# A change to a kernel

A Trainium2 kernel in raw Bass. Each change is traced through the code before it is run; then its result is given, and at the end why.

## The inputs

The reference program's inputs, by name, type and shape:

~~~text
x: float32 [16, 128, 128]
ctx_1024: float32 [16, 128, 128]
L0_xattn_igate_w: float32 [8, 384]
L0_xattn_igate_b: float32 [8]
L0_xattn_fgate_w: float32 [8, 384]
L0_xattn_fgate_b: float32 [8]
L0_xattn_ln_scale: float32 [128]
L0_ffn_k0: bool [256, 512]
L0_ffn_k1: bool [512, 512]
L0_ffn_k2: bool [512, 128]
L0_ffn_s0: float32 []
L0_ffn_s1: float32 []
L0_ffn_s2: float32 []
~~~

## The kernel

This version passes the check below. Parts that the changes do not touch are left out, as marked.

~~~python
from contextlib import ExitStack
import concourse.bass as bass
from concourse import mybir
F32 = mybir.dt.float32
F16 = mybir.dt.float16
U8 = mybir.dt.uint8
ALU = mybir.AluOpType
ACT = mybir.ActivationFunctionType
B, S, D = 16, 128, 128
NH = 8
DH = D // NH
GB = 4
NG = B // GB
FG = 2
NF = B // FG
FFN_LAG = 3
SLOTS = B + FFN_LAG + 2
F = 512
FT = F // 128
FU = 2
FB = 3
LAST = 2 * FT // FU
VW = 32
ONE = DH
TOK = FG * S
XR = 3 * GB
LN_EPS = 1e-5
EPS = 1e-6
LOWEST = -3.0e38
DIRECT = (0, 1)
NEVER = 1e30
QK_SCALE = 1.0 / DH ** 0.5
# ... lines 33 to 35 left out
OUT_SCALE = 8.0 / (X2_SCALE * W0_SCALE * W1_SCALE)
def spread_to(n):
    return sum(i not in DIRECT for i in range(n % (2 * GB), n + 1, 2 * GB))
def masked_to(n):
    return sum(i not in DIRECT for i in range(n + 1))
def ffn_of_slot(n):
    f, r = divmod(n - FFN_LAG, FG)
    early, late = (([(f - 1, 3)], [(f, 0), (f, 1)]), ([(f - 1, LAST)], [(f, 2)]))[r]
    return tuple([(i, m) for i, m in part if 0 <= i < NF] for part in (early, late))
SUMS = [at for n in range(SLOTS) for part in ffn_of_slot(n) for at in part]
HIDDEN_SUMS = [at for at in SUMS if at[1] < LAST]
def sums_to(f, m):
    return SUMS.index((f, m)) + 1
def hidden_to(f, m):
    return HIDDEN_SUMS.index((f, m)) + 1
def xattn_ffn(nc, x, ctx_in, igate_w, igate_b, fgate_w, fgate_b, ln_scale, k0, k1, k2, s0, s1, s2, running_max, out):
    with ExitStack() as stack:
        def sb(name, shape, dt=F32):
            return stack.enter_context(nc.sbuf_tensor(name, shape, dt))
        def ps(name, shape, dt=F32):
            return stack.enter_context(nc.psum_tensor(name, shape, dt))
        def sem(name):
            return stack.enter_context(nc.semaphore(name))
# ... lines 59 to 74 left out
        w1 = sb("w1", [128, FT, F], F16)
        w2 = sb("w2", [128, FT, D], F16)
        xs = sb("xs", [128, B, D])
        cs_in = sb("cs_in", [128, B, D])
        vals = sb("vals", [128, 2, GB, NH, VW])
        xn = sb("xn", [128, 2 * GB, D])
        st_q = sb("st_q", [128, GB, 6])
        mv_q = sb("mv_q", [128, GB, 2])
        ve_q = sb("ve_q", [128, GB])
        rs_q = sb("rs_q", [128, GB])
        qcT = sb("qcT", [128, 2, GB, 2, S])
        q_heads = sb("q_heads", [128, 2, GB, NH // 2, S])
        f_min = sb("f_min", [128, S])
        f_abs = sb("f_abs", [128, S])
        f_exp = sb("f_exp", [128, S])
        f_ln = sb("f_ln", [128, S])
        cumf = sb("cumf", [128, S])
        a_row = sb("a_row", [128, S])
        max_row = sb("max_row", [128, 2, S])
        m_row = sb("m_row", [128, S])
        aT = sb("aT", [128, 2, GB, VW])
        em = sb("em", [128, 2, GB, VW])
        maxb = sb("maxb", [128, 2, GB, NH, S])
        dmat = sb("dmat", [128, 2, NH, S])
        cmat = sb("cmat", [128, 2, NH, S])
        oT = sb("oT", [128, 2, 2, S])
        den = sb("den", [128, 2, NH])
        hatt = sb("hatt", [128, 2, D])
# ... lines 103 to 108 left out
        st_x = sb("st_x", [128, 2, 6])
        mv_x = sb("mv_x", [128, 2, 2])
        ve_x = sb("ve_x", [128, 2])
        rs_x = sb("rs_x", [128, 2])
        x2 = sb("x2", [128, 2, D])
        x2T = sb("x2T", [128, 2, 2, TOK], F16)
        h1 = sb("h1", [128, FT, 2, TOK], F16)
        h2 = sb("h2", [128, FT, 2, TOK], F16)
        outb = sb("outb", [128, 2, FG, D])
        pG = ps("pG", [128, 4, S])
        pS = ps("pS", [128, NH, S])
        pO = ps("pO", [128, 4, S])
        pX = ps("pX", [128, 2, TOK])
        pF = [ps(f"pF{i}", [128, 2, TOK], F32) for i in range(FB)]
        ctx_loaded = [sem(f"ctx_loaded{g}") for g in range(NG)]
        x_loaded = [sem(f"x_loaded{g}") for g in range(NG)]
        gatew_loaded = sem("gatew_loaded")
# ... lines 126 to 144 left out
        turned_out = sem("turned_out")
# ... lines 146 to 154 left out
        heads_spread = [sem(f"heads_spread{p}") for p in range(2)]
        scores_ready = sem("scores_ready")
        exp_ready = sem("exp_ready")
# ... lines 158 to 160 left out
        c_ready = sem("c_ready")
        pv_ready = sem("pv_ready")
        oT_ready = sem("oT_ready")
        o_turned = sem("o_turned")
        o_read = sem("o_read")
# ... lines 166 to 183 left out
        def group_rows(dram, g):
            return dram[GB * g:GB * (g + 1)].rearrange("b s d -> s b d")
        def ffn_place(f, m):
            return pF[SUMS.index((f, m)) % FB][:, :]
        def direct_place(i, half):
            if i == 1 and half == 1:
                return pO[:, :]
            return pF[2 * i + half][:, :].rearrange("p a (h s) -> p (a h) s", s=S)
        def hidden(f, m, part):
            tile = FU * m % FT
            return (h1 if m < LAST // 2 else h2)[:, tile:tile + FU, part]
        def store(sp, f):
            sp.wait_ge(out_ready, f + 1)
            sp.dma_start(out[FG * f:FG * (f + 1)].rearrange("b s d -> s b d"),
                         outb[:, f % 2]).then_inc(out_stored[f % 2], 16)
        block = stack.enter_context(nc.Block())
        @block.sync
        def _(sp):
            def load_x(g):
                sp.dma_start(xs[:, GB * g:GB * (g + 1)], group_rows(x, g)).then_inc(x_loaded[g], 16)
            def load_ctx(g):
                sp.dma_start(cs_in[:, GB * g:GB * (g + 1)], group_rows(ctx_in, g)).then_inc(ctx_loaded[g], 16)
            load_x(0)
            for n, bias in enumerate((igate_b, fgate_b)):
                sp.dma_start(bias_in[:, n:n + 1], bias.rearrange("(h a) -> h a", a=1)).then_inc(gatew_loaded, 16)
            load_x(1)
            load_ctx(1)
            for k_dram, k_in in ((k0, k0_in), (k1, k1_in), (k2, k2_in)):
                sp.dma_start(k_in[:, :, :], k_dram.rearrange("(c p) n -> p c n", p=128)).then_inc(ffnw_loaded, 16)
            load_x(2)
            load_x(3)
            def spread_heads(g):
                sp.wait_ge(q_heads_cleared[g % 2], 1)
                if g >= 2:
                    sp.wait_ge(scores_ready, 2 * GB * (g - 1))
                sp.wait_ge(turned_out, 2 * (g + 1))
                for h in range(NH):
                    sp.dma_start(q_heads[DH * h:DH * (h + 1), g % 2, :, h % 4],
                                  qcT[DH * h:DH * (h + 1), g % 2, :, 0]).then_inc(heads_spread[g % 2], 16)
            for g in range(NG):
                spread_heads(g)
                p = g % 2
                sp.wait_ge(max_ready, g + 1)
                sp.dma_start(running_max[g], max_row[:, p, :]).then_inc(max_stored, 16)
                sp.wait_ge(max_stored, 16 * (g + 1))
                if g >= 2:
                    sp.wait_ge(exp_ready, GB * (g - 1))
                for j in range(GB):
                    if GB * g + j not in DIRECT:
                        sp.dma_start(maxb[:, p, j], running_max[g:g + 1, 32 * j:32 * j + NH].broadcast_to(
                            [128, NH, S])).then_inc(max_spread[p][j], 16)
                if g == 0:
                    load_ctx(2)
                    load_ctx(3)
            for f in range(NF):
                store(sp, f)
            for p in range(2):
                sp.wait_ge(out_stored[p], 16 * (NF // 2))
        @block.tensor
        def _(pe):
            def turn(g, part):
                if part == 1:
                    pe.wait_ge(ctx_loaded[g], 16)
                    if g >= 1:
                        pe.wait_ge(am_ready, g)
                else:
                    pe.wait_ge(xn_ready, GB * (g + 1))
                    pe.wait_ge(turned_out, 2 * g + 1)
                for n in range(GB * g, GB * (g + 1)):
                    last = pe.transpose(pG[:, n % GB], cs_in[:, n] if part == 1 else xn[:, n % (2 * GB)], ident[:, :])
                last.then_inc(turned, 1)
            def gates(g):
                if g == 0:
                    pe.wait_ge(gatew_ready, 1)
                pe.wait_ge(turned_out, 2 * (g + 1))
                for n in range(2):
                    for part, w in enumerate((wq, wkv)):
                        for j in range(GB):
                            last = pe.matmul(pG[32 * j:32 * j + VW, n], w[:, n, :], qcT[:, g % 2, j, part],
                                             start=(part == 0), stop=(part == 1))
                last.then_inc(gates_ready, 1)
            def turn_am(g):
                pe.wait_ge(m_ready, g + 1)
                pe.transpose(pG[:, 2], a_row[:, :], ident[:, :])
                pe.transpose(pG[:, 3], m_row[:, :], ident[:, :]).then_inc(am_turned, 1)
            def spread_max(i):
                g, j = divmod(DIRECT[i], GB)
                pe.wait_ge(max_ready, g + 1)
                for h in range(NH):
                    row = 32 * j + h
                    last = pe.matmul(direct_place(i, h // 4)[:, h % 4], ident[:, row:row + 1].broadcast_to([128, 128]),
                                     max_row[:, g % 2], start=True, stop=True)
                last.then_inc(direct_spread, 1)
            def scores(n):
                g, j = divmod(n, GB)
                if j == 0:
                    pe.wait_ge(heads_spread[g % 2], 16 * NH * (g // 2 + 1))
                for half in range(2):
                    if n >= 1:
                        pe.wait_ge(c_ready, 2 * (n - 1) + half + 1)
                    rows = slice(64 * half, 64 * (half + 1))
                    pe.matmul(pS[:, 4 * half:4 * half + 4].rearrange("p h s -> p (h s)"), qcT[rows, g % 2, j, 1],
                              q_heads[rows, g % 2, j].rearrange("p h s -> p (h s)"),
                              start=True, stop=True).then_inc(scores_ready, 1)
            def weigh(n):
                pe.wait_ge(vals_ready, n // GB + 1)
                if n == 0:
                    pe.wait_ge(direct_masked, 2 * len(DIRECT))
                else:
                    pe.wait_ge(o_read, n)
                for half in range(2):
                    pe.wait_ge(c_ready, 2 * n + half + 1)
                    for i in range(4):
                        h = 4 * half + i
                        last = pe.matmul(pO[32 * i:32 * i + VW, half], vals[:, n // GB % 2, n % GB, h],
                                         cmat[:, n % 2, h], start=True, stop=True)
                last.then_inc(pv_ready, 1)
            def turn_o(n):
                pe.wait_ge(oT_ready, n + 1)
                for half in range(2):
                    last = pe.transpose(pO[:, 2 + half], oT[:, n % 2, half], ident[:, :])
                last.then_inc(o_turned, 1)
            def turn_x2(n):
                f, j = divmod(n, FG)
                if j == 0 and f >= 2:
                    pe.wait_ge(x2T_ready, f - 1)
                pe.wait_ge(x2_ready, n + 1)
                pe.transpose(pX[:, f % 2, S * j:S * (j + 1)], x2[:, n % 2], ident[:, :]).then_inc(x2_turned, 1)
            def ffn(f, m, units=range(FU)):
                at = SUMS.index((f, m))
                if at >= FB and units[0] == 0:
                    f_before, m_before = SUMS[at - FB]
                    if m_before == LAST:
                        pe.wait_ge(out_ready, f_before + 1)
                    else:
                        pe.wait_ge(ffn_low, hidden_to(f_before, m_before))
                bank = ffn_place(f, m)
                if m == LAST:
                    pe.wait_ge(w2_ready, 1)
                    for j in range(FG):
                        for k in range(FT):
                            if j == 0 and k % FU == 0:
                                pe.wait_ge(ffn_low, hidden_to(f, LAST // 2 + k // FU))
                            for part in range(2):
                                last = pe.matmul(bank[:, 0, D * j:D * (j + 1)], h2[:, k, part, S * j:S * (j + 1)],
                                                 w2[:, k], start=(k == 0 and part == 0),
                                                 stop=(k == FT - 1 and part == 1))
                    last.then_inc(ffn_sums, 1)
                    return
                for u in units:
                    tile = (FU * m + u) % FT
                    columns = slice(128 * tile, 128 * (tile + 1))
                    if m < LAST // 2:
                        if m == 0:
                            pe.wait_ge(w0_ready, 1)
                            pe.wait_ge(x2T_ready, f + 1)
                        for part in range(2):
                            last = pe.matmul(bank[:, u], w0[:, columns], x2T[:, f % 2, part],
                                             start=(part == 0), stop=(part == 1))
                    else:
                        pe.wait_ge(w1_ready, 1)
                        for k in range(FT):
                            if u == 0 and k % FU == 0:
                                pe.wait_ge(ffn_low, hidden_to(f, k // FU))
                            for part in range(2):
                                last = pe.matmul(bank[:, u], w1[:, k, columns], h1[:, k, part],
                                                 start=(k == 0 and part == 0), stop=(k == FT - 1 and part == 1))
                if units[-1] == FU - 1:
                    last.then_inc(ffn_sums, 1)
            def keep_busy(products):
                for _ in range(products):
                    pe.matmul(pF[FB - 1][:, 0, 0:128], ident[:, :], ident[:, :], start=True, stop=True)
# ... lines 356 to 362 left out
            for j in range(GB):
                last = pe.matmul(pF[0][32 * j:32 * j + VW, 0, 6 * NH:6 * NH + 2], ident[0:NH, 0:VW], bias_in[:, :], start=True, stop=True)
            last.then_inc(gatew_turned, 1)
            turn(0, 1)
            keep_busy(2)
# ... lines 368 to 374 left out
            scores(0)
            turn(1, 1)
            turn(1, 0)
            gates(1)
            for n in range(SLOTS):
                g, k = divmod(n, GB)
                prepare = n < B and g + 1 < NG
                early, late = ffn_of_slot(n)
                if 0 <= n - 1 < B:
                    weigh(n - 1)
                if 0 <= n - 2 < B:
                    turn_x2(n - 2)
                if prepare and k == 0 and n > 0:
                    gates(g + 1)
                if prepare and (k == 1 and g > 0 or n == 2):
                    turn_am(g + 1)
                if k == 3 and g + 2 < NG:
                    turn(g + 2, 1)
                for f, m in early:
                    if m == LAST:
                        ffn(f, m)
                    else:
                        ffn(f, m, range(FU // 2))
                if 0 < n < FFN_LAG:
                    keep_busy(4)
                if 0 <= n - 1 < B:
                    turn_o(n - 1)
                if 0 < n < B:
                    scores(n)
                if k == 3 and g + 2 < NG:
                    turn(g + 2, 0)
                for f, m in early:
                    if m < LAST:
                        ffn(f, m, range(FU // 2, FU))
                for f, m in late:
                    ffn(f, m)
        @block.scalar
        def _(act):
            own = [0]
            def step(ins):
                own[0] += 1
                ins.then_inc(act_own, 1)
                act.wait_ge(act_own, own[0])
            def turn_out(g, part):
                act.wait_ge(turned, 2 * g + 2 - part)
                if part == 1 and g >= 2:
                    act.wait_ge(scores_ready, 2 * GB * (g - 1))
                act.copy(qcT[:, g % 2, :, part], pG[:, :]).then_inc(turned_out, 1)
            def gate_logs(g):
                act.wait_ge(f_min_ready, g + 1)
                step(act.activation(f_abs[:, :], pG[:, 1], ACT.Abs, bias=gate_b[:, 1:2]))
                step(act.activation(f_exp[:, :], f_abs[:, :], ACT.Exp, scale=-1.0))
                act.activation(f_ln[:, :], f_exp[:, :], ACT.Ln, bias=1.0).then_inc(f_ln_ready, 1)
            def ffn_weights_1():
                act.wait_ge(ffns_ready, 1)
                act.wait_ge(ffnw_loaded, 16 * 3)
                act.activation(w1[:, :, :], k1_in[:, :, :], ACT.Identity, bias=s_work[:, 6:7],
                               scale=s_work[:, 5:6]).then_inc(w1_ready, 1)
            def ffn_weights_0_2():
                for part in range(2):
                    act.activation(w0_part[:, part], k0_in[:, part], ACT.Copy, scale=s_work[:, 4:5]).then_inc(w0_parts, 1)
                act.activation(w2[:, :, :], k2_in[:, :, :], ACT.Copy, bias=-1.0, scale=2.0).then_inc(w2_ready, 1)
            def gate_out(g):
                act.wait_ge(am_turned, g + 1)
                if g >= 2:
                    act.wait_ge(o_read, GB * (g - 1))
                act.copy(aT[:, g % 2].rearrange("p j h -> p (j h)"), pG[:, 2])
                e = em[:, g % 2].rearrange("p j h -> p (j h)")
                step(act.activation(e, pG[:, 3], ACT.Exp, scale=-1.0))
                act.activation(e, e, ACT.Copy, bias=EPS).then_inc(am_ready, 1)
            def decay(n, heads):
                if n >= B:
                    return
                g, j = divmod(n, GB)
                if heads[0] == 0:
                    act.wait_ge(am_ready, g + 1)
                    if n not in DIRECT:
                        act.wait_ge(masked, masked_to(n))
                    if n >= 2:
                        act.wait_ge(c_ready, 2 * (n - 1))
                for h in heads:
                    if n in DIRECT and h % (NH // 2) == 0:
                        act.wait_ge(direct_masked, 2 * DIRECT.index(n) + 2 * h // NH + 1)
                    last = act.activation(dmat[:, n % 2, h], maxb[:, g % 2, j, h], ACT.Exp,
                                          bias=aT[:, g % 2, j, h:h + 1], scale=-1.0)
                if heads[-1] == NH - 1:
                    last.then_inc(exp_ready, 1)
            def take_o(n):
                act.wait_ge(pv_ready, n + 1)
                if n >= 2:
                    act.wait_ge(o_turned, n - 1)
                act.copy(oT[:, n % 2], pO[:, 0:2]).then_inc(oT_ready, 1)
            def x2T_take_high(f):
                act.wait_ge(x2_turned, FG * (f + 1))
                if f >= 2:
                    act.wait_ge(ffn_sums, sums_to(f - 2, LAST // 2 - 1))
                act.copy(x2T[:, f % 2, 0], pX[:, f % 2]).then_inc(x2T_high, 1)
            def high(f, m):
                if m == LAST:
                    return
                act.wait_ge(ffn_sums, sums_to(f, m))
                act.activation(hidden(f, m, 0), ffn_place(f, m), ACT.Relu).then_inc(ffn_high, 1)
# ... lines 477 to 489 left out
            gate_out(0)
            decay(0, range(NH))
            turn_out(1, 1)
            turn_out(1, 0)
            for n in range(SLOTS):
                g, k = divmod(n, GB)
                prepare = n < B and g + 1 < NG
                for f, m in ffn_of_slot(n - 1)[1]:
                    high(f, m)
                if 0 <= n - 1 < B:
                    take_o(n - 1)
                if (n - FFN_LAG) % FG == 0 and 0 <= n - FFN_LAG < B:
                    x2T_take_high((n - FFN_LAG) // FG)
                if prepare and k == 0 and n > 0:
                    gate_logs(g + 1)
                if prepare and k == 1 and g > 0 or n == 2:
                    gate_out(g + 1)
                if k == 3 and g + 2 < NG:
                    turn_out(g + 2, 1)
                decay(n + 1, range(NH // 2))
                if k == 3 and g + 2 < NG:
                    turn_out(g + 2, 0)
                decay(n + 1, range(NH // 2, 3 * NH // 4))
                for f, m in ffn_of_slot(n)[0]:
                    high(f, m)
                decay(n + 1, range(3 * NH // 4, NH))
                if n == 0:
                    gate_logs(1)
        @block.vector
        def _(dve):
            own = [0]
            def mark(ins):
                own[0] += 1
                ins.then_inc(dve_own, 1)
                return own[0]
            def step(ins):
                dve.wait_ge(dve_own, mark(ins))
            def q_statistics(n):
                if n >= B:
                    return None
                if n % GB == 0:
                    dve.wait_ge(x_loaded[n // GB], 16)
                return mark(dve.bn_stats(st_q[:, n % GB], xs[:, n]))
            def q_moments(n, stats):
                if n >= B:
                    return
                dve.wait_ge(dve_own, stats)
                if n >= GB:
                    dve.wait_ge(q_rstd, n - GB + 1)
                dve.bn_aggr(mv_q[:, n % GB], st_q[:, n % GB]).then_inc(q_stats, 1)
            def norm_q(n):
                if n >= B:
                    return
                dve.wait_ge(q_rstd, n + 1)
                dve.wait_ge(q_stats, n + 1)
                if n >= 2 * GB and n % GB == 0:
                    dve.wait_ge(turned, 2 * (n // GB - 1))
                dve.tensor_scalar(xn[:, n % (2 * GB)], xs[:, n], mv_q[:, n % GB, 0:1], rs_q[:, n % GB:n % GB + 1],
                                  ALU.subtract, ALU.mult).then_inc(xn_ready, 1)
            def forget_min(g):
                dve.wait_ge(gates_ready, g + 1)
                dve.tensor_scalar(f_min[:, :], pG[:, 1], gate_b[:, 1:2], 0.0, ALU.add, ALU.min).then_inc(f_min_ready, 1)
            def gate_scans(g):
                dve.wait_ge(f_ln_ready, g + 1)
                dve.wait_ge(f_min_ready, g + 1)
                step(dve.tensor_tensor_scan(cumf[:, :], f_min[:, :], f_ln[:, :], 0.0, ALU.add, ALU.subtract))
                if g >= 1:
                    dve.wait_ge(am_turned, g)
                step(dve.scalar_tensor_tensor(out=a_row[:, :], in0=pG[:, 0], scalar=gate_b[:, 0:1], in1=cumf[:, :],
                                              op0=ALU.add, op1=ALU.subtract))
                if g >= 2:
                    dve.wait_ge(max_stored, 16 * (g - 1))
                dve.tensor_tensor_scan(max_row[:, g % 2], a_row[:, :], a_row[:, :], LOWEST,
                                       ALU.max, ALU.max).then_inc(max_ready, 1)
                dve.wait_ge(max_ready, g + 1)
                dve.tensor_tensor(m_row[:, :], cumf[:, :], max_row[:, g % 2], ALU.add).then_inc(m_ready, 1)
            def direct_mask(i):
                g, j = divmod(DIRECT[i], GB)
                dve.wait_ge(direct_spread, i + 1)
                dve.wait_ge(consts_ready, 1)
                for half in range(2):
                    dve.tensor_tensor(maxb[:, g % 2, j, 4 * half:4 * half + 4], direct_place(i, half),
                                      above[:, :].unsqueeze(1).broadcast_to([128, 4, S]), ALU.max).then_inc(direct_masked, 1)
            def make_c(n):
                dve.wait_ge(exp_ready, n + 1)
                if n >= 2:
                    dve.wait_ge(pv_ready, n - 1)
                for half in range(2):
                    part = slice(4 * half, 4 * half + 4)
                    dve.wait_ge(scores_ready, 2 * n + half + 1)
                    dve.scalar_tensor_tensor(out=cmat[:, n % 2, part].rearrange("p h s -> p (h s)"),
                                             in0=pS[:, part].rearrange("p h s -> p (h s)"), scalar=QK_SCALE,
                                             in1=dmat[:, n % 2, part].rearrange("p h s -> p (h s)"),
                                             op0=ALU.mult, op1=ALU.mult).then_inc(c_ready, 1)
            def by_head(n):
                return pO[:, 2:4].rearrange("p a (i v) -> p (a i) v", v=VW)
            def normalizer_1(n):
                dve.wait_ge(o_turned, n + 1)
                dve.wait_ge(am_ready, n // GB + 1)
                return mark(dve.scalar_tensor_tensor(out=den[:, n % 2], in0=by_head(n)[:, :, ONE], scalar=EPS,
                                                     in1=em[:, n // GB % 2, n % GB, 0:NH],
                                                     op0=ALU.subtract, op1=ALU.max, reverse0=True))
            def normalizer_2(n, before):
                dve.wait_ge(dve_own, before)
                return mark(dve.scalar_tensor_tensor(out=den[:, n % 2], in0=by_head(n)[:, :, ONE], scalar=EPS,
                                                     in1=den[:, n % 2], op0=ALU.add, op1=ALU.max))
            def normalizer_3(n, before):
                dve.wait_ge(dve_own, before)
                return mark(dve.reciprocal(den[:, n % 2], den[:, n % 2]))
            def head_out(n, before):
                dve.wait_ge(dve_own, before)
                dve.tensor_tensor(hatt[:, n % 2].rearrange("p (h d) -> p h d", d=DH), by_head(n)[:, :, 0:DH],
                                  den[:, n % 2].unsqueeze(2).broadcast_to([128, NH, DH]), ALU.mult).then_inc(o_read, 1)
            def h_statistics(n):
                dve.wait_ge(o_read, n + 1)
                return mark(dve.bn_stats(st_h[:, n % 2], hatt[:, n % 2]))
            def h_moments(n, before):
                dve.wait_ge(dve_own, before)
                dve.bn_aggr(mv_h[:, n % 2], st_h[:, n % 2]).then_inc(h_stats, 1)
            def h_centred(n):
                if n == 0:
                    dve.wait_ge(lns_loaded, 16)
                dve.wait_ge(h_stats, n + 1)
                dve.scalar_tensor_tensor(out=hsc[:, n % 2], in0=hatt[:, n % 2], scalar=mv_h[:, n % 2, 0:1],
                                         in1=lns[:, :], op0=ALU.subtract, op1=ALU.mult).then_inc(h_centre, 1)
            def residual(n):
                if not 0 <= n < B:
                    return
                if n >= XR and n % FG == 0:
                    dve.wait_ge(out_ready, (n - XR) // FG + 1)
                dve.wait_ge(h_centre, n + 1)
                dve.wait_ge(h_rstd, n + 1)
                dve.scalar_tensor_tensor(out=x1[:, n % XR], in0=hsc[:, n % 2], scalar=rs_h[:, n % 2:n % 2 + 1],
                                         in1=xs[:, n], op0=ALU.mult, op1=ALU.add).then_inc(x1_ready, 1)
            def x_statistics(n):
                dve.wait_ge(x1_ready, n + 1)
                return mark(dve.bn_stats(st_x[:, n % 2], x1[:, n % XR]))
            def x_moments(n, before):
                dve.wait_ge(dve_own, before)
                dve.bn_aggr(mv_x[:, n % 2], st_x[:, n % 2]).then_inc(x_stats, 1)
            def norm_x(n):
                if not 0 <= n < B:
                    return
                e = n % 2
                dve.wait_ge(x_rstd, n + 1)
                dve.wait_ge(x_stats, n + 1)
                if n >= 2:
                    dve.wait_ge(x2_turned, n - 1)
                dve.tensor_scalar(x2[:, e], x1[:, n % XR], mv_x[:, e, 0:1], rs_x[:, e:e + 1],
                                  ALU.subtract, ALU.mult).then_inc(x2_ready, 1)
            def take_x2T(f):
                dve.wait_ge(x2T_high, f + 1)
                dve.tensor_tensor(x2T[:, f % 2, 1], pX[:, f % 2], x2T[:, f % 2, 0], ALU.subtract).then_inc(x2T_ready, 1)
            def low(f, m):
                if m == LAST:
                    dve.wait_ge(ffn_sums, sums_to(f, m))
                    if f >= 2:
                        dve.wait_ge(out_stored[f % 2], 16 * (f // 2))
                    dve.scalar_tensor_tensor(out=outb[:, f % 2].rearrange("p j d -> p (j d)"), in0=ffn_place(f, m)[:, 0],
                                             scalar=s_work[:, 7:8],
                                             in1=x1[:, FG * f % XR:FG * f % XR + FG].rearrange("p j d -> p (j d)"),
                                             op0=ALU.mult, op1=ALU.add).then_inc(out_ready, 1)
                    return
                dve.wait_ge(ffn_high, hidden_to(f, m))
                dve.scalar_tensor_tensor(out=hidden(f, m, 1), in0=ffn_place(f, m), scalar=0.0, in1=hidden(f, m, 0),
                                         op0=ALU.max, op1=ALU.subtract).then_inc(ffn_low, 1)
            def gate_cols(part):
                return pF[0][0:D, 0, 2 * NH * part:2 * NH * (part + 1)].rearrange("p (n h) -> p n h", n=2)
# ... lines 658 to 661 left out
            def q_group(g):
                at = q_statistics(GB * g)
                for n in range(GB * g, GB * (g + 1)):
                    after = q_statistics(n + 1) if n + 1 < GB * (g + 1) else None
                    q_moments(n, at)
                    at = after
            def norm_group(g):
                for n in range(GB * g, GB * (g + 1)):
                    norm_q(n)
# ... lines 671 to 680 left out
            gate_scans(0)
            q_group(2)
            direct_mask(0)
            direct_mask(1)
            for n in range(SLOTS):
                g, k = divmod(n, GB)
                prepare = n < B and g + 1 < NG
                early, late = ffn_of_slot(n)
                behind = 0 <= n - 1 < B
                for f, m in ffn_of_slot(n - 1)[1]:
                    low(f, m)
                if (n - FFN_LAG) % FG == 0 and 0 <= n - FFN_LAG < B:
                    take_x2T((n - FFN_LAG) // FG)
                if prepare and k == 0 and n > 0:
                    forget_min(g + 1)
                if behind:
                    at = normalizer_1(n - 1)
                    at = normalizer_2(n - 1, at)
                    at = normalizer_3(n - 1, at)
                    head_out(n - 1, at)
                    h_moments(n - 1, h_statistics(n - 1))
                    h_centred(n - 1)
                if n < B:
                    make_c(n)
                if n == 0:
                    forget_min(1)
                    norm_group(2)
                    gate_scans(1)
                if prepare and k == 0 and n > 0:
                    gate_scans(g + 1)
                if behind:
                    residual(n - 1)
                    x_moments(n - 1, x_statistics(n - 1))
                if n < GB:
                    q_moments(n + 3 * GB, q_statistics(n + 3 * GB))
                for f, m in early:
                    low(f, m)
                if n in (GB + 1, GB + 2):
                    norm_q(2 * n + 2)
                    norm_q(2 * n + 3)
                norm_x(n - 1)
        @block.gpsimd
        def _(pool):
            own = [0]
            def step(ins):
                own[0] += 1
                ins.then_inc(pool_own, 1)
                pool.wait_ge(pool_own, own[0])
            def rstd(dst, var, work, scale):
                step(pool.tensor_scalar(work, var, LN_EPS, scale, ALU.add, ALU.mult))
                return pool.tensor_tensor(dst, work, minus_half[:, :], ALU.pow)
            def q_scale(n, count=1):
                if n >= B:
                    return
                e = n % GB
                pool.wait_ge(q_stats, n + count)
                if n >= GB:
                    pool.wait_ge(xn_ready, n + count - GB)
                step(pool.tensor_scalar(ve_q[:, e:e + count], mv_q[:, e:e + count, 1], LN_EPS, None, ALU.add))
                pool.tensor_tensor(rs_q[:, e:e + count], ve_q[:, e:e + count],
                                   minus_half[:, :].broadcast_to([128, count]), ALU.pow).then_inc(q_rstd, count)
            def take_values(g):
                pool.wait_ge(ctx_loaded[g], 16)
                if g >= 2:
                    pool.wait_ge(pv_ready, GB * (g - 1))
                pool.tensor_copy(vals[:, g % 2, :, :, 0:DH].rearrange("p j h d -> p (j h) d"),
                                 cs_in[:, GB * g:GB * (g + 1)].rearrange("p j (h d) -> p (j h) d", d=DH)).then_inc(vals_ready, 1)
            def mask(n):
                if n >= B:
                    return
                g, j = divmod(n, GB)
                if n in DIRECT:
                    return
                pool.wait_ge(max_spread[g % 2][j], 16 * spread_to(n))
                pool.affine_select(out=maxb[:, g % 2, j], in_=maxb[:, g % 2, j], compare_op=ALU.is_ge, fill=NEVER,
                                   base=0, pattern=[[0, NH], [1, S]], channel_multiplier=-1).then_inc(masked, 1)
            def h_scale(n):
                e = n % 2
                pool.wait_ge(h_stats, n + 1)
                if n >= 2:
                    pool.wait_ge(x1_ready, n - 1)
                rstd(rs_h[:, e:e + 1], mv_h[:, e, 1:2], ve_h[:, e:e + 1], 1.0).then_inc(h_rstd, 1)
            def x_scale(n):
                e = n % 2
                pool.wait_ge(x_stats, n + 1)
                if n >= 2:
                    pool.wait_ge(x2_ready, n - 1)
                rstd(rs_x[:, e:e + 1], mv_x[:, e, 1:2], ve_x[:, e:e + 1], X2_SCALE ** -2).then_inc(x_rstd, 1)
            def ffn_scalars():
                pool.wait_ge(ffns_loaded, 16 * 3)
                step(pool.tensor_scalar(s_work[:, 0:2], s_in[:, 0:2], 0.0, 2.0, ALU.is_ge, ALU.mult))
                step(pool.tensor_scalar(s_work[:, 0:2], s_work[:, 0:2], 1.0, None, ALU.subtract))
                step(pool.tensor_tensor(s_work[:, 2:4], s_work[:, 0:2], s_in[:, 0:2], ALU.mult))
                step(pool.tensor_scalar(s_work[:, 4:5], s_work[:, 0:1], W0_SCALE, None, ALU.mult))
                step(pool.tensor_scalar(s_work[:, 5:6], s_work[:, 1:2], 2.0 * W1_SCALE, None, ALU.mult))
                step(pool.tensor_scalar(s_work[:, 6:7], s_work[:, 1:2], -W1_SCALE, None, ALU.mult))
                step(pool.tensor_tensor(s_work[:, 7:8], s_work[:, 2:3], s_work[:, 3:4], ALU.mult))
                step(pool.tensor_tensor(s_work[:, 7:8], s_work[:, 7:8], s_in[:, 2:3], ALU.mult))
                pool.tensor_scalar(s_work[:, 7:8], s_work[:, 7:8], OUT_SCALE, None, ALU.mult).then_inc(ffns_ready, 1)
            def ffn_weights_0():
                pool.wait_ge(w0_parts, 2)
                pool.tensor_tensor(w0[:, :], w0_part[:, 0], w0_part[:, 1], ALU.subtract).then_inc(w0_ready, 1)
# ... lines 783 to 809 left out
_INS = ['x', 'ctx_1024', 'L0_xattn_igate_w', 'L0_xattn_igate_b', 'L0_xattn_fgate_w', 'L0_xattn_fgate_b',
        'L0_xattn_ln_scale', 'L0_ffn_k0', 'L0_ffn_k1', 'L0_ffn_k2', 'L0_ffn_s0', 'L0_ffn_s1', 'L0_ffn_s2']
def kernel(**inputs):
# ... lines 813 to 817 left out
    for name in _INS:
        a = np.ascontiguousarray(inputs[name])
        arrays[f"in_{name}"] = a
        args.append(nc.dram_tensor(f"in_{name}", a.shape, mybir.dt.from_np(a.dtype), kind="ExternalInput").ap())
    running_max = nc.dram_tensor("running_max", [NG, 128, S], F32, kind="Internal").ap()
    out = nc.dram_tensor("out", [B, S, D], F32, kind="ExternalOutput").ap()
# ... lines 824 to 827 left out
~~~

## The check

Each version is built for the chip and then run in the instruction-level simulator with its race detector on. The run must end, and the outputs must be finite and agree with the reference within bounds. A version can fail by a data race, a semaphore race, a deadlock, NaN or inf, wrong values, a read of memory that it has not written, or a refusal by the build. The simulator fills memory that was never written with NaN and refuses most reads of bytes that still belong to an earlier tile. The race detector takes semaphore waits and drains, with what follows from them, as order. Queue order serves between TensorE's matmuls and transposes, except in the row-tile case below; on another engine it does not order a compute instruction's write after an earlier compute instruction's read, whatever the distance. It also counts as data races, when nothing orders them, two engines on one PSUM bank and 32-partition quadrant, reads included; two matmuls from different row tiles of one tiling mode into one bank and quadrant; and two Pool instructions in which different Q7 cores both read or both write the same 16 partitions, the cores being counted from each operand's start partition. A wait on an engine's compute instruction covers its earlier compute instructions. Most reads of SBUF or PSUM bytes last written under another tensor's name are refused, padding included.

## Change 1, to the kernel above

~~~diff
--- before.py
+++ after.py
@@ -13,8 +13,8 @@
 NG = B // GB
 FG = 2
 NF = B // FG
-FFN_LAG = 3
-SLOTS = B + FFN_LAG + 2
+FFN_LAG = 4
+SLOTS = B + FFN_LAG + FG
 F = 512
 FT = F // 128
 FU = 2
@@ -40,8 +40,8 @@
     return sum(i not in DIRECT for i in range(n + 1))
 def ffn_of_slot(n):
     f, r = divmod(n - FFN_LAG, FG)
-    early, late = (([(f - 1, 3)], [(f, 0), (f, 1)]), ([(f - 1, LAST)], [(f, 2)]))[r]
-    return tuple([(i, m) for i, m in part if 0 <= i < NF] for part in (early, late))
+    parts = (([(f, 0), (f, 1)], [(f - 1, 3)], []), ([(f, 2)], [], [(f - 1, LAST)]))[r]
+    return tuple([(i, m) for i, m in part if 0 <= i < NF] for part in parts)
 SUMS = [at for n in range(SLOTS) for part in ffn_of_slot(n) for at in part]
 HIDDEN_SUMS = [at for at in SUMS if at[1] < LAST]
 def sums_to(f, m):
@@ -82,7 +82,7 @@
         mv_q = sb("mv_q", [128, GB, 2])
         ve_q = sb("ve_q", [128, GB])
         rs_q = sb("rs_q", [128, GB])
-        qcT = sb("qcT", [128, 2, GB, 2, S])
+        qcT = sb("qcT", [128, NG, GB, 2, S])
         q_heads = sb("q_heads", [128, 2, GB, NH // 2, S])
         f_min = sb("f_min", [128, S])
         f_abs = sb("f_abs", [128, S])
@@ -92,8 +92,8 @@
         a_row = sb("a_row", [128, S])
         max_row = sb("max_row", [128, 2, S])
         m_row = sb("m_row", [128, S])
-        aT = sb("aT", [128, 2, GB, VW])
-        em = sb("em", [128, 2, GB, VW])
+        aT = sb("aT", [128, NG, GB, VW])
+        em = sb("em", [128, NG, GB, VW])
         maxb = sb("maxb", [128, 2, GB, NH, S])
         dmat = sb("dmat", [128, 2, NH, S])
         cmat = sb("cmat", [128, 2, NH, S])
@@ -112,8 +112,8 @@
         rs_x = sb("rs_x", [128, 2])
         x2 = sb("x2", [128, 2, D])
         x2T = sb("x2T", [128, 2, 2, TOK], F16)
-        h1 = sb("h1", [128, FT, 2, TOK], F16)
-        h2 = sb("h2", [128, FT, 2, TOK], F16)
+        h1 = sb("h1", [128, 2, FT, 2, TOK], F16)
+        h2 = sb("h2", [128, 2, FT, 2, TOK], F16)
         outb = sb("outb", [128, 2, FG, D])
         pG = ps("pG", [128, 4, S])
         pS = ps("pS", [128, NH, S])
@@ -191,7 +191,7 @@
             return pF[2 * i + half][:, :].rearrange("p a (h s) -> p (a h) s", s=S)
         def hidden(f, m, part):
             tile = FU * m % FT
-            return (h1 if m < LAST // 2 else h2)[:, tile:tile + FU, part]
+            return (h1 if m < LAST // 2 else h2)[:, f % 2, tile:tile + FU, part]
         def store(sp, f):
             sp.wait_ge(out_ready, f + 1)
             sp.dma_start(out[FG * f:FG * (f + 1)].rearrange("b s d -> s b d"),
@@ -219,7 +219,7 @@
                 sp.wait_ge(turned_out, 2 * (g + 1))
                 for h in range(NH):
                     sp.dma_start(q_heads[DH * h:DH * (h + 1), g % 2, :, h % 4],
-                                  qcT[DH * h:DH * (h + 1), g % 2, :, 0]).then_inc(heads_spread[g % 2], 16)
+                                  qcT[DH * h:DH * (h + 1), g, :, 0]).then_inc(heads_spread[g % 2], 16)
             for g in range(NG):
                 spread_heads(g)
                 p = g % 2
@@ -259,7 +259,7 @@
                 for n in range(2):
                     for part, w in enumerate((wq, wkv)):
                         for j in range(GB):
-                            last = pe.matmul(pG[32 * j:32 * j + VW, n], w[:, n, :], qcT[:, g % 2, j, part],
+                            last = pe.matmul(pG[32 * j:32 * j + VW, n], w[:, n, :], qcT[:, g, j, part],
                                              start=(part == 0), stop=(part == 1))
                 last.then_inc(gates_ready, 1)
             def turn_am(g):
@@ -282,7 +282,7 @@
                     if n >= 1:
                         pe.wait_ge(c_ready, 2 * (n - 1) + half + 1)
                     rows = slice(64 * half, 64 * (half + 1))
-                    pe.matmul(pS[:, 4 * half:4 * half + 4].rearrange("p h s -> p (h s)"), qcT[rows, g % 2, j, 1],
+                    pe.matmul(pS[:, 4 * half:4 * half + 4].rearrange("p h s -> p (h s)"), qcT[rows, g, j, 1],
                               q_heads[rows, g % 2, j].rearrange("p h s -> p (h s)"),
                               start=True, stop=True).then_inc(scores_ready, 1)
             def weigh(n):
@@ -325,7 +325,7 @@
                             if j == 0 and k % FU == 0:
                                 pe.wait_ge(ffn_low, hidden_to(f, LAST // 2 + k // FU))
                             for part in range(2):
-                                last = pe.matmul(bank[:, 0, D * j:D * (j + 1)], h2[:, k, part, S * j:S * (j + 1)],
+                                last = pe.matmul(bank[:, 0, D * j:D * (j + 1)], h2[:, f % 2, k, part, S * j:S * (j + 1)],
                                                  w2[:, k], start=(k == 0 and part == 0),
                                                  stop=(k == FT - 1 and part == 1))
                     last.then_inc(ffn_sums, 1)
@@ -346,7 +346,7 @@
                             if u == 0 and k % FU == 0:
                                 pe.wait_ge(ffn_low, hidden_to(f, k // FU))
                             for part in range(2):
-                                last = pe.matmul(bank[:, u], w1[:, k, columns], h1[:, k, part],
+                                last = pe.matmul(bank[:, u], w1[:, k, columns], h1[:, f % 2, k, part],
                                                  start=(k == 0 and part == 0), stop=(k == FT - 1 and part == 1))
                 if units[-1] == FU - 1:
                     last.then_inc(ffn_sums, 1)
@@ -378,22 +378,21 @@
             gates(1)
             for n in range(SLOTS):
                 g, k = divmod(n, GB)
-                prepare = n < B and g + 1 < NG
-                early, late = ffn_of_slot(n)
+                first, halves, last = ffn_of_slot(n)
+                whole = [at for at in first if at[1] < LAST // 2]
+                halves = halves + [at for at in first if at[1] >= LAST // 2]
                 if 0 <= n - 1 < B:
                     weigh(n - 1)
-                if 0 <= n - 2 < B:
-                    turn_x2(n - 2)
-                if prepare and k == 0 and n > 0:
-                    gates(g + 1)
-                if prepare and (k == 1 and g > 0 or n == 2):
+                if k == 1 and g + 1 < NG:
                     turn_am(g + 1)
+                if k == 2 and g + 2 < NG:
+                    turn(g + 2, 1)
                 if k == 3 and g + 2 < NG:
-                    turn(g + 2, 1)
-                for f, m in early:
-                    if m == LAST:
-                        ffn(f, m)
-                    else:
+                    gates(g + 2)
+                for f, m in whole:
+                    ffn(f, m)
+                if n % FG != FFN_LAG % FG:
+                    for f, m in halves:
                         ffn(f, m, range(FU // 2))
                 if 0 < n < FFN_LAG:
                     keep_busy(4)
@@ -401,12 +400,16 @@
                     turn_o(n - 1)
                 if 0 < n < B:
                     scores(n)
-                if k == 3 and g + 2 < NG:
+                if k == 2 and g + 2 < NG:
                     turn(g + 2, 0)
-                for f, m in early:
-                    if m < LAST:
-                        ffn(f, m, range(FU // 2, FU))
-                for f, m in late:
+                if n % FG == FFN_LAG % FG:
+                    for f, m in halves:
+                        ffn(f, m, range(FU // 2))
+                if 0 <= n - 2 < B:
+                    turn_x2(n - 2)
+                for f, m in halves:
+                    ffn(f, m, range(FU // 2, FU))
+                for f, m in last:
                     ffn(f, m)
         @block.scalar
         def _(act):
@@ -417,9 +420,7 @@
                 act.wait_ge(act_own, own[0])
             def turn_out(g, part):
                 act.wait_ge(turned, 2 * g + 2 - part)
-                if part == 1 and g >= 2:
-                    act.wait_ge(scores_ready, 2 * GB * (g - 1))
-                act.copy(qcT[:, g % 2, :, part], pG[:, :]).then_inc(turned_out, 1)
+                act.copy(qcT[:, g, :, part], pG[:, :]).then_inc(turned_out, 1)
             def gate_logs(g):
                 act.wait_ge(f_min_ready, g + 1)
                 step(act.activation(f_abs[:, :], pG[:, 1], ACT.Abs, bias=gate_b[:, 1:2]))
@@ -436,10 +437,8 @@
                 act.activation(w2[:, :, :], k2_in[:, :, :], ACT.Copy, bias=-1.0, scale=2.0).then_inc(w2_ready, 1)
             def gate_out(g):
                 act.wait_ge(am_turned, g + 1)
-                if g >= 2:
-                    act.wait_ge(o_read, GB * (g - 1))
-                act.copy(aT[:, g % 2].rearrange("p j h -> p (j h)"), pG[:, 2])
-                e = em[:, g % 2].rearrange("p j h -> p (j h)")
+                act.copy(aT[:, g].rearrange("p j h -> p (j h)"), pG[:, 2])
+                e = em[:, g].rearrange("p j h -> p (j h)")
                 step(act.activation(e, pG[:, 3], ACT.Exp, scale=-1.0))
                 act.activation(e, e, ACT.Copy, bias=EPS).then_inc(am_ready, 1)
             def decay(n, heads):
@@ -456,7 +455,7 @@
                     if n in DIRECT and h % (NH // 2) == 0:
                         act.wait_ge(direct_masked, 2 * DIRECT.index(n) + 2 * h // NH + 1)
                     last = act.activation(dmat[:, n % 2, h], maxb[:, g % 2, j, h], ACT.Exp,
-                                          bias=aT[:, g % 2, j, h:h + 1], scale=-1.0)
+                                          bias=aT[:, g, j, h:h + 1], scale=-1.0)
                 if heads[-1] == NH - 1:
                     last.then_inc(exp_ready, 1)
             def take_o(n):
@@ -493,26 +492,29 @@
             turn_out(1, 0)
             for n in range(SLOTS):
                 g, k = divmod(n, GB)
-                prepare = n < B and g + 1 < NG
+                first = ffn_of_slot(n)[0]
                 for f, m in ffn_of_slot(n - 1)[1]:
                     high(f, m)
                 if 0 <= n - 1 < B:
                     take_o(n - 1)
-                if (n - FFN_LAG) % FG == 0 and 0 <= n - FFN_LAG < B:
-                    x2T_take_high((n - FFN_LAG) // FG)
-                if prepare and k == 0 and n > 0:
-                    gate_logs(g + 1)
-                if prepare and k == 1 and g > 0 or n == 2:
+                for f, m in first:
+                    if m < LAST // 2:
+                        high(f, m)
+                if k == 1 and g + 1 < NG:
                     gate_out(g + 1)
-                if k == 3 and g + 2 < NG:
+                if k == 2 and g + 2 < NG:
                     turn_out(g + 2, 1)
                 decay(n + 1, range(NH // 2))
+                if k == 2 and g + 2 < NG:
+                    turn_out(g + 2, 0)
                 if k == 3 and g + 2 < NG:
-                    turn_out(g + 2, 0)
-                decay(n + 1, range(NH // 2, 3 * NH // 4))
-                for f, m in ffn_of_slot(n)[0]:
-                    high(f, m)
-                decay(n + 1, range(3 * NH // 4, NH))
+                    gate_logs(g + 2)
+                decay(n + 1, range(NH // 2, NH))
+                for f, m in first:
+                    if m >= LAST // 2:
+                        high(f, m)
+                if n % FG == 1 and 0 <= n - 3 < B:
+                    x2T_take_high((n - 3) // FG)
                 if n == 0:
                     gate_logs(1)
         @block.vector
@@ -570,24 +572,24 @@
                 for half in range(2):
                     dve.tensor_tensor(maxb[:, g % 2, j, 4 * half:4 * half + 4], direct_place(i, half),
                                       above[:, :].unsqueeze(1).broadcast_to([128, 4, S]), ALU.max).then_inc(direct_masked, 1)
-            def make_c(n):
-                dve.wait_ge(exp_ready, n + 1)
-                if n >= 2:
-                    dve.wait_ge(pv_ready, n - 1)
-                for half in range(2):
-                    part = slice(4 * half, 4 * half + 4)
-                    dve.wait_ge(scores_ready, 2 * n + half + 1)
-                    dve.scalar_tensor_tensor(out=cmat[:, n % 2, part].rearrange("p h s -> p (h s)"),
-                                             in0=pS[:, part].rearrange("p h s -> p (h s)"), scalar=QK_SCALE,
-                                             in1=dmat[:, n % 2, part].rearrange("p h s -> p (h s)"),
-                                             op0=ALU.mult, op1=ALU.mult).then_inc(c_ready, 1)
+            def make_c(n, half):
+                if half == 0:
+                    dve.wait_ge(exp_ready, n + 1)
+                    if n >= 2:
+                        dve.wait_ge(pv_ready, n - 1)
+                part = slice(4 * half, 4 * half + 4)
+                dve.wait_ge(scores_ready, 2 * n + half + 1)
+                dve.scalar_tensor_tensor(out=cmat[:, n % 2, part].rearrange("p h s -> p (h s)"),
+                                         in0=pS[:, part].rearrange("p h s -> p (h s)"), scalar=QK_SCALE,
+                                         in1=dmat[:, n % 2, part].rearrange("p h s -> p (h s)"),
+                                         op0=ALU.mult, op1=ALU.mult).then_inc(c_ready, 1)
             def by_head(n):
                 return pO[:, 2:4].rearrange("p a (i v) -> p (a i) v", v=VW)
             def normalizer_1(n):
                 dve.wait_ge(o_turned, n + 1)
                 dve.wait_ge(am_ready, n // GB + 1)
                 return mark(dve.scalar_tensor_tensor(out=den[:, n % 2], in0=by_head(n)[:, :, ONE], scalar=EPS,
-                                                     in1=em[:, n // GB % 2, n % GB, 0:NH],
+                                                     in1=em[:, n // GB, n % GB, 0:NH],
                                                      op0=ALU.subtract, op1=ALU.max, reverse0=True))
             def normalizer_2(n, before):
                 dve.wait_ge(dve_own, before)
@@ -684,41 +686,54 @@
             direct_mask(1)
             for n in range(SLOTS):
                 g, k = divmod(n, GB)
-                prepare = n < B and g + 1 < NG
-                early, late = ffn_of_slot(n)
+                first = ffn_of_slot(n)[0]
                 behind = 0 <= n - 1 < B
-                for f, m in ffn_of_slot(n - 1)[1]:
-                    low(f, m)
-                if (n - FFN_LAG) % FG == 0 and 0 <= n - FFN_LAG < B:
-                    take_x2T((n - FFN_LAG) // FG)
-                if prepare and k == 0 and n > 0:
-                    forget_min(g + 1)
                 if behind:
                     at = normalizer_1(n - 1)
+                for f, m in ffn_of_slot(n - 1)[1] + ffn_of_slot(n - 1)[2]:
+                    low(f, m)
+                if behind:
                     at = normalizer_2(n - 1, at)
+                for f, m in first:
+                    if m == 0:
+                        low(f, m)
+                if behind:
                     at = normalizer_3(n - 1, at)
+                norm_x(n - 2)
+                if n < B:
+                    make_c(n, 0)
+                if behind:
                     head_out(n - 1, at)
-                    h_moments(n - 1, h_statistics(n - 1))
-                    h_centred(n - 1)
                 if n < B:
-                    make_c(n)
+                    make_c(n, 1)
                 if n == 0:
                     forget_min(1)
                     norm_group(2)
                     gate_scans(1)
-                if prepare and k == 0 and n > 0:
+                if behind:
+                    at = h_statistics(n - 1)
+                if k == 3 and g + 2 < NG:
+                    forget_min(g + 2)
+                if n % FG == 1 and 0 <= n - 3 < B:
+                    take_x2T((n - 3) // FG)
+                if behind:
+                    h_moments(n - 1, at)
+                for f, m in first:
+                    if m > 0:
+                        low(f, m)
+                if behind:
+                    h_centred(n - 1)
+                if k == 0 and 0 < g < NG - 1:
                     gate_scans(g + 1)
+                if n < GB:
+                    q_at = q_statistics(n + 3 * GB)
+                if n == GB + 1:
+                    norm_group(3)
                 if behind:
                     residual(n - 1)
                     x_moments(n - 1, x_statistics(n - 1))
                 if n < GB:
-                    q_moments(n + 3 * GB, q_statistics(n + 3 * GB))
-                for f, m in early:
-                    low(f, m)
-                if n in (GB + 1, GB + 2):
-                    norm_q(2 * n + 2)
-                    norm_q(2 * n + 3)
-                norm_x(n - 1)
+                    q_moments(n + 3 * GB, q_at)
         @block.gpsimd
         def _(pool):
             own = [0]
~~~

### Trace

1. The diff, in order.
- `FFN_LAG` goes from 3 to 4, and `SLOTS = B + FFN_LAG + FG` = 22 (it was 21).
- `ffn_of_slot` returns three lists; `SUMS`, `HIDDEN_SUMS` and the pF bank order follow.
- `qcT`, `aT`, `em` get NG group places; `h1`, `h2` get an `f % 2` place. All index uses follow.
- PE: `turn_am` in k==1, `turn` in k==2, `gates` in k==3; whole FFN sums come early, halves around `turn_o`/`scores`, `turn_x2` late, `last` at the end.
- ACT: the `scores_ready` wait in `turn_out` and the `o_read` wait in `gate_out` go; `high`, `gate_logs`, `x2T_take_high` move.
- DVE: `make_c` is split in halves; `low`, `norm_x(n - 2)`, `take_x2T`, `forget_min`, `gate_scans`, `norm_group(3)` and the statistics move.

2. Space. `qcT` grows by 8 KiB, `h1` and `h2` by 4 KiB each, `aT` and `em` by 1 KiB each, 18 KiB in all. The printed large SBUF tensors now add up to about 146 KiB, against about 208 KiB usable by the Trainium skill's SBUF page. Some allocations are left out, so the total cannot be formed, but the room is wide. PSUM is unchanged: pG 1, pS 2, pO 1, pX 1, pF 3, eight banks.

3. Order of sums. Slot 4: (0,0),(0,1). Slot 5: (0,2). Slot 6: (1,0),(1,1),(0,3). Slot 7: (1,2),(0,4). Slot 8: (2,0),(2,1),(1,3). Slot 20: (7,3). Slot 21: `divmod(17, 2)` = (8,1), so the third list is (7,4). PE issues `whole`, `halves`, `last` in this same order, so the `ffn_sums` values agree.

4. Does ACT follow `HIDDEN_SUMS`? Slot 4 takes (0,0),(0,1); slot 5 (0,2); slot 6 (1,0),(1,1); slot 7 (0,3),(1,2). The list is the same, and the last, (7,3), is taken in slot 21. The `ffn_high` counts hold.

5. DVE `low`. Slot 4 takes (0,0),(0,1); slot 5 (0,2); slot 6 (1,0),(1,1); slot 7 (0,3),(1,2); slot 8 (0,4), then (2,0),(2,1). The `LAST` sum comes only from `ffn_of_slot(n - 1)[2]`, one slot after PE forms it.

6. Does the final one get its slot? `low(6,4)` comes at n = 20, from slot 19: `divmod(15, 2)` = (7,1). `low(7,4)` needs n - 1 = 21, so n = 22. The loop is `for n in range(SLOTS)`, n = 0 to 21. At n = 21 the lists used are slot 20's (7,3) and slot 21's `first`, which is empty since f = 8 is not below NF. The loop's last statement is `q_moments(n + 3 * GB, q_at)`, followed directly by `@block.gpsimd`; no tail handles it. In the old code `LAST` was in `early`, taken in its own slot, so 21 slots were enough.

7. Consequence. `out_ready` is incremented only in `low` with `m == LAST`: f = 0 to 6, so it stops at 7. SP runs `store(sp, f)` for f in range(8), and `store(7)` does `sp.wait_ge(out_ready, 8)`. Nothing can raise it. SP never ends, whatever the schedule. The remaining places decide whether something else is met earlier.

8. pF reuse. (1,0), at 3, waits `ffn_low` 1. (2,0), at 8, waits for (0,3), `ffn_low` 6, from DVE slot 7. (1,3), at 10, waits `out_ready` 1 from `low(0,4)` in DVE slot 8; that follows `normalizer_1(7)`, whose `turn_o(7)` PE issues before this wait. No cycle there. `keep_busy` at n = 3 now adds writes to pF[2] before (0,2) in slot 5; `weigh(0)` has already waited `direct_masked` 4.

9. h1/h2 reuse. `high(f,0)` waits for a sum in slot 2f+4, after (f-2,3) in slot 2f+2. `high(f,2)` waits for a sum in slot 2f+5, after (f-2,4) in slot 2f+3. PE completes matmuls in program order by the Trainium skill's TensorE page. Both places are free.

10. pX is one bank holding both parities. Can `turn_x2(2)` into `pX[:, 1]` meet the readers of `pX[:, 0]`? It stands late in PE slot 4, after `ffn(0,0)` waited `x2T_ready` 1, and `take_x2T` waited `x2T_high`. In general `turn_x2(2f)` in slot 2f+2 follows `ffn(f-1,0)`, which waits `x2T_ready` f. The rule that two engines must not share bank and quadrant is kept.

11. pG. `turn(2,1)` in slot 2 waits `am_ready` 2 from `gate_out(1)` in ACT slot 1, behind `turn_am(1)`, `m_ready` 2 and the DVE scans of slot 0. `gates(2)` in slot 3 waits `turned_out` 6 from ACT slot 2. `forget_min(2)` and `gate_logs(2)` follow in slot 3, `gate_scans(2)` in slot 4, `turn_am(2)` in slot 5, `turn(3,1)` in slot 6. Group 3's gates and scans come in slots 7 to 9. No reader is overtaken.

12. Removed waits. `scores_ready` guarded the reuse of `qcT`, and `o_read` that of `em` and `aT`; each group now has its own place, so nothing is overwritten. The `q_heads` reuse still has its SP wait.

13. DVE moves. `make_c(n, 0)` before `head_out(n - 1)` needs `scores(n)`, which PE reaches without `o_read` n. `norm_x(n - 2)` needs x statistics from slot n - 1. `x_moments(n)` overwrites `mv_x` after a `dve_own` wait on a later DVE instruction than `norm_x(n - 2)`, and that covers the read. `norm_q(12)` in slot 5 waits `turned` 4, so `xn[4]` was read. `residual(12)` waits `out_ready` 1 from slot 8; `residual(14)` waits 2 from slot 10.

14. Pool's main loop is left out; the printed waits of `x_scale(n)` (on `x_stats` n+1 and `x2_ready` n-1) are met from DVE slots n+1 and n. Its unseen order is no basis for a verdict.

15. Weighing. Races on pX, pG, pF, h1 and h2 are closed by the waits above, and space is ample. The one certain fault is the missing DVE slot 22: `low(7,4)` never runs, `out_ready` ends at 7, and SP stays at the wait for 8. The forecast is a hang at the end of the run.

Verdict before the run: it deadlocks (chance of passing: 2 in 100).

### Result

The version deadlocked.

~~~text
DeadlockException: Deadlock detected!
simulate(): machine quiescent with 5 timeline(s) still parked — deadlock:
  Core 0: SP is stuck at I-149 (DMACopy, kernel.py:197): out_ready (Sem171) is 7 and must be >= 8. Everything found on this core that adds to it has run; DVE I-2471 (TensorScalarPtr, kernel.py:650) is the last in program order.
  Core 0: ACT is stuck at I-2761 (EventSemaphore, just after kernel.py:475): barrier_Pool_Activation_PE_DVE_SP_release (Sem97) is 0 and must be >= 1. PL I-2770 (EventSemaphore) would add 4, but comes 1 instruction after I-2769, where PL is stuck.
  Core 0: PE is stuck at I-2763 (EventSemaphore, just after kernel.py:328): barrier_Pool_Activation_PE_DVE_SP_release (Sem97) is 0 and must be >= 1. PL I-2770 (EventSemaphore) would add 4, but comes 1 instruction after I-2769, where PL is stuck.
  Core 0: PL is stuck at I-2769 (EventSemaphore, just after kernel.py:746): barrier_Pool_Activation_PE_DVE_SP_gather (Sem96) is 3 and must be >= 4. SP I-2766 (Drain, just after kernel.py:197) would add 1, but comes 3 instructions after I-149, where SP is stuck.
  Core 0: DVE is stuck at I-2765 (EventSemaphore, just after kernel.py:656): barrier_Pool_Activation_PE_DVE_SP_release (Sem97) is 0 and must be >= 1. PL I-2770 (EventSemaphore) would add 4, but comes 1 instruction after I-2769, where PL is stuck.
~~~

## Trying a fix

Steps 6 and 7 found it: the message's `out_ready` at 7, needed 8 at the store line 197, is the missing `low(7, LAST)`. The DVE loop must run once more, at n = 22; widening only that loop leaves the left-out Pool code as it ran.

~~~diff
--- before.py
+++ after.py
@@ -685,5 +685,5 @@
             direct_mask(0)
             direct_mask(1)
-            for n in range(SLOTS):
+            for n in range(SLOTS + 1):
                 g, k = divmod(n, GB)
                 first = ffn_of_slot(n)[0]
~~~

At n = 22 the DVE reads slot 21's third list, (7, LAST), and raises `out_ready` to 8; every other branch is guarded off, and slot 22's own first list is empty. `SUMS` and all other engines stay the same, and no space is added. `low(7, LAST)` waits for 48 on `out_stored[1]`, which stores 1, 3 and 5 supply. The remaining risk is a race or wrong value that the hang hid, small since steps 8 to 13 held. Chance of passing: 90 in 100.

The patched version passed the check.

The run confirms that only DVE's trip count was short, and settles for the simulator that no race or wrong value lay behind the hang; the patched version was not run on a chip. The patch cures the fault by supplying the missing instruction, adds no wait beyond the two that this call of `low` brings, on `ffn_sums` and `out_stored[1]`, and gives up no part of the change. `SLOTS` is another place to mend; it would also lengthen the other loops that use it.

## Why change 1 failed

The deciding rule, that a wait no instruction in the program can satisfy never ends, rests on the code. Before the change (f - 1, `LAST`) stood in `early`, which PE and DVE both took in the same slot, so the last one came at n = 20, inside a loop of 21 slots. A chip would hang as well: the increment is absent from the program, and the last two batches' output would never be stored (not run).

The trace in hindsight. The forecast was right, and steps 6 and 7 decided it. The slot lists of step 3, the places 3, 8 and 10 in `SUMS` that step 8 uses and the 18 KiB of growth in step 2 recount correctly. Step 14 rightly gave no verdict on Pool's left-out main loop. The patched version keeps every reordering and every removal of a wait cleared in steps 8 to 13, so its pass settles for the simulator that those raise no race or cycle; for a chip they rest on the code and the skill pages.

To carry over. When a software-pipelined loop moves a consumer to "previous slot" work such as `ffn_of_slot(n - 1)[2]`, compute the slot of the last item on the producer and on each consumer, and check that the trip count covers the later one.
